# A change to a kernel

A Trainium2 kernel in raw Bass for eight cores. Each change is traced through the code before it is run; then its result is given, and at the end why.

## The inputs

From the reference program:

~~~python
kernel_name = 'mk_seq_postln_d1_jaxref_r8_9bd5e5'
_drawn_inputs = setup_inputs
def setup_inputs(seed: int=0):
    np.random.seed(seed)
    _w = jnp.asarray
    def _L0_attn_setup():
        import jax, jax.numpy as jnp
        import numpy as np
        B, S, E, H = (2, 256, 128, 16)
        D = E // H
        key = jax.random.key(seed)
        k1, k2, k3 = jax.random.split(key, 3)
        x = jax.random.normal(k1, (B, S, E), dtype=jnp.float32)
        lim_qkv = np.sqrt(6.0 / (E + 3 * E)).astype(np.float32)
        lim_out = np.sqrt(6.0 / (E + E)).astype(np.float32)
        w_qkv = jax.random.uniform(k2, (E, 3 * E), jnp.float32, -lim_qkv, lim_qkv)
        w_out = jax.random.uniform(k3, (E, E), jnp.float32, -lim_out, lim_out)
        return {'x': x, 'w_qkv': w_qkv, 'w_out': w_out}
    _L0_attn_in = _L0_attn_setup()
    def _L0_ffn_setup():
        import jax, jax.numpy as jnp
        import numpy as np
        E, H, I, K = (8, 128, 256, 2)
        B, S = (4, 256)
        key = jax.random.key(seed)
        k1, k2, k3, k4 = jax.random.split(key, 4)
        x = jax.random.normal(k1, (B, S, H), dtype=jnp.float32)
        router_w = jax.random.uniform(k2, (E, H), dtype=jnp.float32, minval=-1.0, maxval=1.0) / np.sqrt(H).astype(np.float32)
        w13 = jax.random.normal(k3, (E, H, 2 * I), dtype=jnp.float32) * 0.02
        w2 = jax.random.normal(k4, (E, I, H), dtype=jnp.float32) * 0.02
        return {'x': x, 'router_w': router_w, 'w13': w13, 'w2': w2}
    _L0_ffn_in = _L0_ffn_setup()
    _d = {'L0_attn_x': _L0_attn_in['x'], 'L0_attn_w_qkv': _L0_attn_in['w_qkv'], 'L0_attn_w_out': _L0_attn_in['w_out'], 'L0_ffn_router_w': _L0_ffn_in['router_w'], 'L0_ffn_w13': _L0_ffn_in['w13'], 'L0_ffn_w2': _L0_ffn_in['w2']}
    _x0 = _d['L0_attn_x']
    _d['L0_attn_x'] = jax.random.normal(jax.random.fold_in(jax.random.key(seed), 1), (4, 1024, 128), dtype=_x0.dtype)
    del _x0
    return _d
def setup_inputs(seed=0):
    import zlib
    import numpy as np
    out = dict(_drawn_inputs(seed))
    spreads = {}
    factors = {'L0_ffn_router_w': 8.0, 'L0_ffn_w13': 8.0, 'L0_ffn_w2': 8.0}
    for name, (base, spread) in spreads.items():
        noise = np.random.default_rng([zlib.crc32(name.encode()), seed]).standard_normal(out[name].shape)
        drawn = base * np.exp(spread * noise) if base else spread * noise
        out[name] = jnp.asarray(drawn.astype(out[name].dtype))
    for name, factor in factors.items():
        out[name] = (out[name] * factor).astype(out[name].dtype)
    return out
~~~

## The kernel

This version passes the check below. Parts that the changes do not touch are left out, as marked.

~~~python
from contextlib import ExitStack
import concourse.bass as bass
from concourse import mybir
F32 = mybir.dt.float32
BF16 = mybir.dt.bfloat16
F32R = mybir.dt.float32r
U32 = mybir.dt.uint32
ALU = mybir.AluOpType
ACT = mybir.ActivationFunctionType
AX_X = mybir.AxisListType.X
CORES = 8
P = 128
B, S, E = 4, 1024, 128
H, D = 16, 8
OWN = B * S // CORES
BANK = 512
GROUPS = 2
G = OWN // GROUPS
GT = G // P
KEY_TILES = S // P
PAIRS = H // 2
PGS = GROUPS * PAIRS
QH = 4
QUADS = GROUPS * H // QH
KT = 2
PER_PAIR = KEY_TILES // KT
PER_QUAD = 2 * PER_PAIR
ENTRIES = PGS * PER_PAIR
SCALE = float(D) ** -0.5
EPS = 1e-5
PARTS = 2
Q_PART = [0, 0, 1]
K_PART = [0, 1, 0]
TERMS = len(Q_PART)
STRIDE = TERMS + 1
SLOT = STRIDE * D
SLOTS = P // SLOT
DEPTH = H // SLOTS
SIGNS = 4
ROW_GROUPS = [(1, 2), (2, 4)]
AHEAD = 8
TURN_AFTER = 0
IDLE_STEP, IDLE_MORE = 6, 3
IDLE_FROM = 0
LATE_AT = [1, 2, 3, 5, 6]
TURN_OUT = 5
IDLE_UNTIL = 8
IDLE_COLS = 256
UNITS = 2 * GT
LAG = 2
PBUF = 4
IDLE_AGAIN, IDLE_END, IDLE_LAST = ENTRIES - AHEAD - LAG, ENTRIES - 4, 2
VCOLS = 32
NX, NI = 8, 256
FIRST_SHARES = 2
TAKEN = 2
BLOCKS = NI // P
STEPS = GROUPS * NX
DLAG = 4
HBUF = 6
SILUS = 4
SLAG = 2
NORMS = 2 * GROUPS * GT
MINUS_ONES = -1.0058441162109375
def slot_of(pair):
    return (0, 2, 2, 0)[pair % 4], pair // 2
def head_columns():
    head_at = {}
    for pair in range(PAIRS):
        slot, at = slot_of(pair)
        for head in range(2):
            head_at[at, slot + head] = 2 * pair + head
    depths = [(0, 1), *ROW_GROUPS]
    return [head_at[at, slot] * D + d for first, last in depths for slot in range(SLOTS) for d in range(D) for at in range(first, last)]
def rows_of_heads():
    signs = [[0.0] * SIGNS for _ in range(P)]
    for slot in range(SLOTS):
        signs[slot * SLOT + TERMS][3] = -1.0
        for d in range(D):
            for t in range(TERMS):
                row = slot * SLOT + d * STRIDE + t
                signs[row][0] = -float(Q_PART[t])
                signs[row][2] = -float(K_PART[t])
    return signs
LATE = [("q", 0), ("k", 0), ("k", 1), ("v", 0), ("v", 1)]
LATE_PARTS = 3
def fill_order():
    fills = []
    for n in range(-AHEAD, ENTRIES):
        if n >= 0:
            fills.append(("scores", n))
        if n + AHEAD < ENTRIES:
            fills.append(("maxima", n + AHEAD))
    return fills
FILLS = fill_order()
FILL_OF = {fill: i for i, fill in enumerate(FILLS)}
BUFFERS = 3
def buffer_of(kind, n):
    return (FILL_OF[kind, n] + BUFFERS - 1) % BUFFERS
def fill_before(kind, n):
    i = FILL_OF[kind, n] - BUFFERS
    return FILLS[i] if i >= 0 else None
def turn_step(pg):
    return (pg + 1) * UNITS - AHEAD + TURN_AFTER
def pair_turned_at(n):
    return [pg for pg in range(PGS) if turn_step(pg) == n]
def need(engine, semaphore, count):
    if count > 0:
        engine.wait_ge(semaphore, count)
def post_ln_block(nc, head_rows, xT, xres, w_qkv, w_out, router_t, w13, w2, out):
    share_scratch = nc.dram_tensor("share_scratch", (GROUPS, NX * GT, P), F32).ap()
    with ExitStack() as ctx:
        def sb(name, shape, dt=F32):
            return ctx.enter_context(nc.sbuf_tensor(name, shape, dt))
        def bank(name, columns=BANK):
            return ctx.enter_context(nc.psum_tensor(name, [P, columns], F32))
        def sem(name):
            return ctx.enter_context(nc.semaphore(name))
        ident = sb("ident", [P, P])
        ident_r = sb("ident_r", [P, P], F32R)
        minus_half = sb("minus_half", [P, NORMS])
# ... lines 122 to 129 left out
        w13_hi = sb("w13_hi", [P, NX, 2 * NI], F32R)
        w13_lo = sb("w13_lo", [P, NX, 2 * NI], F32R)
        w2_sb = sb("w2_sb", [P, NX, BLOCKS, E])
        w13_in = sb("w13_in", [P, WBUF, 2 * NI])
        zero_sb = sb("zero_sb", [P, IDLE_COLS], BF16)
        signs_sb = sb("signs_sb", [P, SIGNS])
        unread = sb("unread", [P, 1])
        QX = sb("QX", [P, DEPTH, OWN], F32R)
        KX = sb("KX", [P, DEPTH, S], F32R)
        VX = sb("VX", [P, KEY_TILES, H, VCOLS])
        probs = sb("probs", [P, PBUF, QH, G])
        maxima = sb("maxima", [P, 2, 2, 2, GT])
        row_max = sb("row_max", [P, 2, 2, GT])
        shift_sb = sb("shift_sb", [2 * GT, P], F32R)
        oT_sb = sb("oT_sb", [P, 2, P])
        inv_sum = sb("inv_sum", [P, QH, GT])
        att_sb = sb("att_sb", [P, GROUPS, GT, E])
        attT_sb = sb("attT_sb", [P, G])
        xres_sb = sb("xres_sb", [P, GROUPS, GT, E])
        res_sb = sb("res_sb", [P, GT, E])
        stats = sb("stats", [P, NORMS, 6])
        moment = sb("moment", [P, NORMS, 2])
        var = sb("var", [P, 2, NORMS])
        x1_sb = sb("x1_sb", [P, GT, E])
        x1T_sb = sb("x1T_sb", [P, G])
        x1T_hi = sb("x1T_hi", [P, GROUPS, G], F32R)
# ... lines 156 to 168 left out
        xT_sb = early.enter_context(nc.sbuf_tensor("xT_sb", [P, S], F32))
        q_parts = early.enter_context(nc.sbuf_tensor("q_parts", [P, PARTS, OWN], F32R))
        k_parts = early.enter_context(nc.sbuf_tensor("k_parts", [P, PARTS, S], F32R))
# ... lines 172 to 176 left out
        psO = bank("psO")
        psM = bank("psM")
        psB = [wide[buffer_of("scores", ENTRIES - BUFFERS + i)] for i in range(BUFFERS)]
        psY = [psO[:, g * G:(g + 1) * G] for g in range(GROUPS)]
        y_turned_in = [[psM[:, t * P:(t + 1) * P] for t in range(GT)], [psB[(STEPS - 3 + t) % BUFFERS][:, 0:P] for t in range(GT)]]
        qk_in, v_in, signs_in = sem("qk_in"), sem("v_in"), sem("signs_in")
        weights_cleared, rows_spread = sem("weights_cleared"), sem("rows_spread")
        x_in = [sem(f"x_in{i}") for i in range(2)]
        weights_in, xres_in = sem("weights_in"), sem("xres_in")
        experts_in = [sem(f"experts_in{e}") for e in range(NX)]
        w_high, w_split = sem("w_high"), sem("w_split")
        ident_step, ident_ready, ident_rounded = sem("ident_step"), sem("ident_ready"), sem("ident_rounded")
        constants_ready, vx_ready = sem("constants_ready"), sem("vx_ready")
        zero_ready = sem("zero_ready")
        projected, lifted, first_laid = sem("projected"), sem("lifted"), sem("first_laid")
        late_projected, late_read = sem("late_projected"), sem("late_read")
        q_cleared, kx_cleared = sem("q_cleared"), sem("kx_cleared")
        part_high, part_low = sem("part_high"), sem("part_low")
        k_rows_in, q_rows_in = ([sem(f"{name}_rows_in{i}") for i in range(len(ROW_GROUPS))] for name in "kq")
        keys_scored, max_done, row_max_ready = sem("keys_scored"), sem("max_done"), sem("row_max_ready")
        max_turned = sem("max_turned")
        shift_copied, shift_in = sem("shift_copied"), sem("shift_in")
        scores_ready, exp_done, pv_done = sem("scores_ready"), sem("exp_done"), sem("pv_done")
        out_copied, out_turned, normalized = sem("out_copied"), sem("out_turned"), sem("normalized")
        att_turned, attT_ready, proj_ready = sem("att_turned"), sem("attT_ready"), sem("proj_ready")
        residual_ready, var_ready, root_ready = sem("residual_ready"), sem("var_ready"), sem("root_ready")
        x1_ready, x1_turned = sem("x1_ready"), sem("x1_turned")
        x1T_ready, x1T_high, x1T_split = sem("x1T_ready"), sem("x1T_high"), sem("x1T_split")
        logits_ready, shifted_ready, ranked_ready, router_exp = sem("logits_ready"), sem("shifted_ready"), sem("ranked_ready"), sem("router_exp")
        gates_ready, shares_turned = sem("gates_ready"), sem("shares_turned")
        shares_copied, shares_stored = sem("shares_copied"), sem("shares_stored")
        shares_in = [[sem(f"shares_in{g}_{piece}") for piece in range(2)] for g in range(GROUPS)]
        dve_step = sem("dve_step")
        gate_ready, up_ready, silu_done, up_used = sem("gate_ready"), sem("up_ready"), sem("silu_done"), sem("up_used")
# ... lines 211 to 213 left out
        FIRST = [(QX[:, 0, :], psO[:, :], 0, 0), (KX[:, 0, 0:BANK], psM[:, :], 1, 0), (KX[:, 0, BANK:S], wide[1][:, 0:BANK], 1, 1)]
        def late_bank(j):
            return (psO, psM, psO, psO, psM)[j]
        def parts_of(i, part):
            kind, half = LATE[i]
            return q_parts[:, part, :] if kind == "q" else k_parts[:, part, half * BANK:(half + 1) * BANK]
        def signs(kind):
            first = 0 if kind == "q" else 2
            return signs_sb[:, first:first + 1], signs_sb[:, first + 1:first + 2]
        part_ready = [part_high, part_low]
        def lay_rows(engine, i, t, tile, parts, part, chunks, laid):
            first, last = ROW_GROUPS[i]
            columns, pitch = parts.shape[2], parts.shape[1] * parts.shape[2]
            rows = tile[t:t + 1, first:first + 1, :].bitcast(F32)
            depths = last - first
            source = parts[first * SLOTS * D:, part, :].bitcast(F32)
            engine.wait_ge(part_ready[part], chunks)
            engine.dma_start(bass.AP(rows.tensor, rows.offset, [[STRIDE * DEPTH * columns, P // STRIDE], [columns, depths], [1, columns]]),
                             bass.AP(source.tensor, source.offset, [[pitch, SLOTS * D * depths], [1, columns]])).then_inc(laid[i], 16)
        def lay_q(engine, i, t):
            lay_rows(engine, i, t, QX, q_parts, Q_PART[t], 1, q_rows_in)
        def lay_k(engine, i, t):
            lay_rows(engine, i, t, KX, k_parts, K_PART[t], LATE_PARTS, k_rows_in)
        Q_TERMS = list(range(TERMS))
        K_TERMS = sorted(range(TERMS), key=lambda t: K_PART[t])
        block = ctx.enter_context(nc.Block())
        @block.sync
        def _(sp):
            sp.dma_start(xT_sb[:, 0:BANK], xT[:, 0:BANK]).then_inc(x_in[0], 16)
            sp.wait_ge(qk_in, 16)
            sp.wait_ge(x_in[0], 16)
            sp.dma_start(xT_sb[:, BANK:S], xT[:, BANK:S]).then_inc(x_in[1], 16)
            sp.dma_start(w_v_sb[:, :], w_qkv[:, 2 * E:3 * E]).then_inc(v_in, 16)
            def load_expert(e):
                sp.dma_start(w13_in[:, e % WBUF, :], w13[e]).then_inc(experts_in[e], 16)
                sp.dma_start(w2_sb[:, e, :, :], w2[e].rearrange("(k p) h -> p k h", p=P)).then_inc(experts_in[e], 16)
            for e in range(2):
                load_expert(e)
            def load_shift(pg):
                g, pair = divmod(pg, PAIRS)
                slot, at = slot_of(pair)
                sp.wait_ge(shift_copied, pg + 1)
                row = slot * SLOT + TERMS
                first = QX[row:row + 1, at:at + 1, g * G:(g + 1) * G].bitcast(F32)
                sp.dma_start(bass.AP(first.tensor, first.offset, [[SLOT * DEPTH * OWN, 2], [P, GT], [1, P]]),
                             shift_sb[:, :].bitcast(F32)).then_inc(shift_in, 16)
            def spread_shares(g):
                sp.wait_ge(shares_copied, g + 1)
                sp.dma_start(share_scratch[g], shares_sb[:, :]).then_inc(shares_stored, 16)
                sp.wait_ge(shares_stored, (g + 1) * 16)
                for piece, (first, last) in enumerate(((0, FIRST_SHARES), (FIRST_SHARES, NX))):
                    row = share_scratch[g:g + 1, first * GT:last * GT, :].rearrange("o r p -> o (r p)")
                    sp.dma_start(share_in[:, g, first:last, :].rearrange("p e t -> p (e t)"),
                                 row.to_broadcast([P, (last - first) * G])).then_inc(shares_in[g][piece], 16)
            sp.wait_ge(kx_cleared, 1)
            sp.wait_ge(q_cleared, 1)
            for t in Q_TERMS:
                lay_q(sp, 0, t)
            for pg in range(PGS):
                load_shift(pg)
                if pg == 0:
                    for t in K_TERMS:
                        if K_PART[t] == 1:
                            lay_k(sp, 0, t)
                    for t in Q_TERMS:
                        lay_q(sp, 1, t)
                if pg == 1:
                    for t in K_TERMS:
                        lay_k(sp, 1, t)
                if pg == 2:
                    for e in range(2, WBUF):
                        load_expert(e)
                if pg == 4:
                    sp.dma_start(wout_sb[:, :], w_out).then_inc(weights_in, 16)
                    sp.dma_start(router_sb[:, :], router_t).then_inc(weights_in, 16)
                    sp.dma_start(xres_sb[:, :, :, :], xres.rearrange("p (g t h) -> p g t h", g=GROUPS, t=GT)).then_inc(xres_in, 16)
                if 3 <= pg < 3 + NX - WBUF:
                    e = WBUF + pg - 3
                    sp.wait_ge(w_split, e - WBUF + 1)
                    load_expert(e)
            for g in range(GROUPS):
                spread_shares(g)
            for g in range(GROUPS):
                sp.wait_ge(out_ready, g + 1)
                sp.dma_start(out[:, g * GT * E:(g + 1) * GT * E].rearrange("p (t h) -> p t h", t=GT),
                             out_sb[:, g, :, :]).then_inc(out_stored, 16)
            sp.wait_ge(out_stored, GROUPS * 16)
        @block.gpsimd
        def _(pool):
            nc.gpsimd.memset(ident[:, :], 0.0).then_inc(ident_step, 1)
            pool.wait_ge(ident_step, 1)
            nc.gpsimd.affine_select(out=ident[:, :], in_=ident[:, :], compare_op=ALU.not_equal, fill=1.0, base=0,
                                    pattern=[[-1, P]], channel_multiplier=1).then_inc(ident_ready, 1)
            nc.gpsimd.memset(KX[:, 1:DEPTH, :].rearrange("p a t -> p (a t)").bitcast(F32), -1.0).then_inc(kx_cleared, 1)
            nc.gpsimd.memset(VX[:, :, :, :], 0.0).then_inc(ident_step, 1)
            pool.wait_ge(ident_step, 2)
# ... lines 310 to 314 left out
            def low_part(i):
                pool.wait_ge(part_high, i + 1)
                pool.wait_ge(late_read, i + 1)
                nc.gpsimd.tensor_tensor(parts_of(i, 1), late_x[:, i, :], parts_of(i, 0).bitcast(F32), ALU.subtract).then_inc(part_low, 1)
            def low_weights(e):
                pool.wait_ge(w_high, e + 1)
                nc.gpsimd.tensor_tensor(w13_lo[:, e, :], w13_in[:, e % WBUF, :], w13_hi[:, e, :].bitcast(F32), ALU.subtract).then_inc(w_split, 1)
            def root(n):
                pool.wait_ge(var_ready, n + 1)
                blocks = slice(n * GT, (n + 1) * GT)
                nc.gpsimd.tensor_tensor(var[:, 0, blocks], moment[:, blocks, 1], minus_half[:, blocks], ALU.pow).then_inc(root_ready, 1)
            def low_tokens(g):
                pool.wait_ge(x1T_high, g + 1)
                nc.gpsimd.tensor_tensor(x1T_lo[:, g, :], x1T_sb[:, :], x1T_hi[:, g, :].bitcast(F32), ALU.subtract).then_inc(x1T_split, 1)
# ... lines 329 to 339 left out
        def _(pe):
            def project(i):
                _, target, which, half = FIRST[i]
                pe.wait_ge(x_in[half], 16)
                nc.tensor.matmul(target, w_rows_sb[:, which, :], xT_sb[:, half * BANK:(half + 1) * BANK],
                                 start=True, stop=True).then_inc(projected, 1)
            for i in range(len(FIRST)):
                pe.wait_ge(rows_spread, FIRST[i][2] + 1)
                project(i)
            def idle_products(count, target, adds=False):
                for _ in range(count):
                    nc.tensor.matmul(target, zero_sb[:, 0:P], zero_sb[:, 0:target.shape[1]], start=not adds, stop=not adds)
            def buffer_free(kind, n):
                former = fill_before(kind, n)
                if former is not None:
                    pe.wait_ge(exp_done if former[0] == "scores" else max_done, former[1] + 1)
            def score_max(m):
                pg, v = divmod(m, UNITS)
                g, pair = divmod(pg, PAIRS)
                half, tile = divmod(v, GT)
                slot, at = slot_of(pair)
                for i, (first, last) in enumerate(ROW_GROUPS):
                    if (g, v) == (0, 0) and pair % 2 == 0 and at == first:
                        pe.wait_ge(k_rows_in[i], TERMS * 16)
                        pe.wait_ge(q_rows_in[i], TERMS * 16)
# ... lines 365 to 367 left out
                target = wide[buffer_of("maxima", m)]
                for head in range(2):
                    rows = slice((slot + head) * SLOT, (slot + head + 1) * SLOT)
                    token = g * G + tile * P
                    last = nc.tensor.matmul(target[:, head * BANK:(head + 1) * BANK], QX[rows, at, token:token + P],
                                            KX[rows, at, half * BANK:(half + 1) * BANK], start=True, stop=True)
                last.then_inc(keys_scored, 1)
            def score(n):
                pg, j = divmod(n, PER_PAIR)
                g, pair = divmod(pg, PAIRS)
                slot, at = slot_of(pair)
                if j == 0:
                    pe.wait_ge(shift_in, (pg + 1) * 16)
                buffer_free("scores", n)
                target = wide[buffer_of("scores", n)]
                for k in range(KT):
                    keys = slice((j * KT + k) * P, (j * KT + k + 1) * P)
                    for head in range(2):
                        rows = slice((slot + head) * SLOT, (slot + head + 1) * SLOT)
                        last = nc.tensor.matmul(target[:, head * BANK + k * G:head * BANK + (k + 1) * G], KX[rows, at, keys],
                                                QX[rows, at, g * G:(g + 1) * G], start=True, stop=True)
                last.then_inc(scores_ready, 1)
            def times_v(n):
                pg, j = divmod(n, PER_PAIR)
                pair = pg % PAIRS
                pe.wait_ge(exp_done, n + 1)
                if j == 0:
                    need(pe, out_copied, pg)
                elif n < IDLE_UNTIL:
                    idle_products(IDLE_MORE, psO[:, pg % 2 * P:(pg % 2 + 1) * P], adds=True)
                elif IDLE_AGAIN <= n < IDLE_END:
                    idle_products(IDLE_LAST, psO[:, pg % 2 * P:(pg % 2 + 1) * P], adds=True)
                for k in range(KT):
                    for head in range(2):
                        for t in range(GT):
                            at = (head * GT + t) * VCOLS
                            last = nc.tensor.matmul(psO[at:at + VCOLS, pg % 2 * P:(pg % 2 + 1) * P], VX[:, j * KT + k, 2 * pair + head, :],
                                                    probs[:, n % PBUF, head * KT + k, t * P:(t + 1) * P],
                                                    start=(j == 0 and k == 0), stop=(j == PER_PAIR - 1 and k == KT - 1))
                last.then_inc(pv_done, 1)
            misc_reader = [(first_laid, 2)]
            def take_misc(reader, count):
                if misc_reader:
                    pe.wait_ge(*misc_reader.pop())
                misc_reader.append((reader, count))
            def project_late(j):
                kind, half = LATE[j]
                if late_bank(j) is psM:
                    take_misc(late_read, j + 1)
                else:
                    pe.wait_ge(*((late_read, 1 if j == 2 else j) if j > 0 else (first_laid, 1)))
                if kind == "v":
                    pe.wait_ge(v_in, 16)
                    pe.wait_ge(x_in[half], 16)
                    tiles = KEY_TILES // 2
                    for u in range(tiles):
                        token = (half * tiles + u) * P
                        last = nc.tensor.matmul(late_bank(j)[:, u * P:(u + 1) * P], xT_sb[:, token:token + P], w_v_sb[:, :], start=True, stop=True)
                else:
                    last = nc.tensor.matmul(late_bank(j)[:, :], w_qk_sb[:, 0 if kind == "q" else 1, :],
                                            xT_sb[:, half * BANK:(half + 1) * BANK], start=True, stop=True)
                last.then_inc(late_projected, 1)
            def turn_max(pg):
                take_misc(shift_copied, pg + 1)
                pe.wait_ge(row_max_ready, pg + 1)
                nc.tensor.transpose(psM[0:2 * GT, 0:P], row_max[:, pg % 2].rearrange("p h t -> p (h t)"), ident[:, :]).then_inc(max_turned, 1)
            def turn_out(i):
                take_misc(normalized, i + 1)
                pe.wait_ge(out_copied, 2 * (i + 1))
                for odd in range(2):
                    last = nc.tensor.transpose(psM[:, odd * P:(odd + 1) * P], oT_sb[:, odd, :], ident[:, :])
                last.then_inc(out_turned, 1)
            def turn_att(g):
                take_misc(attT_ready, g + 1)
                pe.wait_ge(normalized, (g + 1) * QUADS // GROUPS)
                for t in range(GT):
                    last = nc.tensor.transpose(psM[:, t * P:(t + 1) * P], att_sb[:, g, t, :], ident[:, :])
                last.then_inc(att_turned, 1)
            def project_out(g):
                take_misc(residual_ready, g + 1)
                if g == 0:
                    pe.wait_ge(weights_in, 2 * 16)
                for t in range(GT):
                    last = nc.tensor.matmul(psM[:, t * P:(t + 1) * P], attT_sb[:, t * P:(t + 1) * P], wout_sb[:, :], start=True, stop=True)
                last.then_inc(proj_ready, 1)
            def turn_x1(g):
                take_misc(x1T_ready, g + 1)
                pe.wait_ge(x1_ready, g + 1)
                for t in range(GT):
                    last = nc.tensor.transpose(psM[:, t * P:(t + 1) * P], x1_sb[:, t, :], ident[:, :])
                last.then_inc(x1_turned, 1)
            def route(g):
                take_misc(ranked_ready, g + 1)
                for t in range(GT):
                    last = nc.tensor.matmul(psM[:, t * NX:(t + 1) * NX], x1T_sb[:, t * P:(t + 1) * P], router_sb[:, :], start=True, stop=True)
                last.then_inc(logits_ready, 1)
            def turn_shares(g):
                take_misc(shares_copied, g + 1)
                pe.wait_ge(gates_ready, g + 1)
                nc.tensor.transpose(psM[:, 0:P], shares[:, :, :].rearrange("p e t -> p (e t)"), ident[:, :]).then_inc(shares_turned, 1)
            def turn_y():
                take_misc(out_ready, 1)
                pe.wait_ge(y_copied, 1)
                for t in range(GT):
                    nc.tensor.transpose(y_turned_in[0][t], yT_sb[:, t * P:(t + 1) * P], ident[:, :]).then_inc(y_turned, 1)
            def last_down():
                f = STEPS - 1
                pe.wait_ge(h_done, f + 1)
                pe.wait_ge(up_used, f)
                pe.wait_ge(out_copied, PGS)
                for t in range(GT):
                    for blk in range(BLOCKS):
                        nc.tensor.matmul(y_turned_in[1][t], hT[:, f % HBUF, blk, t * P:(t + 1) * P], w2_sb[:, f % NX, blk, :], start=(blk == 0), stop=False)
                pe.wait_ge(y_copied, 2)
                for t in range(GT):
                    nc.tensor.matmul(y_turned_in[1][t], yT_sb[:, t * P:(t + 1) * P], ident[:, :], start=False, stop=True).then_inc(y_turned, 1)
            def three_passes(target, high, low, high_t, low_t):
                nc.tensor.matmul(target, high, high_t, start=True, stop=False)
                nc.tensor.matmul(target, high, low_t, start=False, stop=False)
                return nc.tensor.matmul(target, low, high_t, start=False, stop=True)
            def gate_or_up(f, which):
                g, e = divmod(f, NX)
                tokens = x1T_hi[:, g, :], x1T_lo[:, g, :]
                for blk in range(BLOCKS):
                    cols = slice(which * NI + blk * P, which * NI + (blk + 1) * P)
                    at = which * BANK + blk * G
                    last = three_passes(psB[f % BUFFERS][:, at:at + G], w13_hi[:, e, cols], w13_lo[:, e, cols], *tokens)
                return last
            def gate(f):
                if f % NX == 0:
                    pe.wait_ge(x1T_split, f // NX + 1)
                if f == 0:
                    pe.wait_ge(w_split, NX)
                    pe.wait_ge(max_done, ENTRIES)
                    pe.wait_ge(ident_rounded, 1)
                if f < BUFFERS:
                    pe.wait_ge(exp_done, ENTRIES - BUFFERS + 1 + f)
                need(pe, silu_done, f - BUFFERS + 1)
                gate_or_up(f, 0).then_inc(gate_ready, 1)
            def up(f):
                need(pe, up_used, f - BUFFERS + 1)
                gate_or_up(f, 1).then_inc(up_ready, 1)
            def down(f):
                g, e = divmod(f, NX)
                y_bank = psY[g]
                if e == 0:
                    need(pe, y_copied, g)
                    nc.tensor.matmul(y_bank, ident_r[:, :], x1T_hi[:, g, :], start=True, stop=False)
                    nc.tensor.matmul(y_bank, ident_r[:, :], x1T_lo[:, g, :], start=False, stop=False)
                pe.wait_ge(h_done, f + 1)
                for blk in range(BLOCKS):
                    last = nc.tensor.matmul(y_bank, w2_sb[:, e, blk, :], hT[:, f % HBUF, blk, :], start=False,
                                            stop=(f in (NX - 1, STEPS - 2) and blk == BLOCKS - 1))
                last.then_inc(y_ready, 1)
            for n in range(-AHEAD, ENTRIES + LAG):
                if 0 <= n < ENTRIES:
                    score(n)
                if n + AHEAD < ENTRIES:
                    score_max(n + AHEAD)
                if n + AHEAD in LATE_AT:
                    project_late(LATE_AT.index(n + AHEAD))
                if n == IDLE_FROM:
                    pe.wait_ge(zero_ready, 1)
                    pe.wait_ge(late_read, len(LATE))
                if IDLE_FROM <= n < LAG:
                    idle_products(IDLE_STEP, psO[:, 0:G])
                if n >= LAG:
                    times_v(n - LAG)
                for pg in pair_turned_at(n):
                    if pg == 0:
                        pe.wait_ge(ident_ready, 1)
                    turn_max(pg)
                if PER_QUAD < n < ENTRIES - PER_QUAD and n % PER_QUAD == TURN_OUT or n == LAST_TURN:
                    turn_out(n // PER_QUAD - 1)
                if n == AT_TURN:
                    turn_att(0)
                if n == AT_PROJECT:
                    project_out(0)
                if n == AT_X1:
                    turn_x1(0)
                if n == AT_ROUTE:
                    route(0)
                if n == AT_SHARES:
                    turn_shares(0)
# ... lines 552 to 578 left out
        def _(act):
# ... lines 580 to 589 left out
            def lift_first(i):
                if i == 0:
                    act.wait_ge(signs_in, 16)
                act.wait_ge(projected, i + 1)
                scale, bias = signs("q" if i == 0 else "k")
                nc.scalar.activation(lift[:, i, :], FIRST[i][1], ACT.Identity, scale=scale, bias=bias).then_inc(lifted, 1)
            def read_late(j):
                kind, half = LATE[j]
                act.wait_ge(late_projected, j + 1)
                if kind == "v":
                    tiles = KEY_TILES // 2
                    act.wait_ge(vx_ready, 1)
                    nc.scalar.copy(VX[:, half * tiles:(half + 1) * tiles, :, 0:D],
                                   late_bank(j)[:, :].rearrange("p (u h d) -> p u h d", u=tiles, d=D)).then_inc(late_read, 1)
                else:
                    nc.scalar.copy(parts_of(j, 0), late_bank(j)[:, :]).then_inc(part_high, 1)
                    nc.scalar.copy(late_x[:, j, :], late_bank(j)[:, :]).then_inc(late_read, 1)
            def high_weights(e):
                act.wait_ge(experts_in[e], 2 * 16)
                nc.scalar.copy(w13_hi[:, e, :], w13_in[:, e % WBUF, :]).then_inc(w_high, 1)
            def exponentiate(n):
                act.wait_ge(scores_ready, n + 1)
                need(act, pv_done, n - PBUF + 1)
                nc.scalar.activation(probs[:, n % PBUF].rearrange("p h t -> p (h t)"), wide[buffer_of("scores", n)][:, :], ACT.Exp, scale=SCALE).then_inc(exp_done, 1)
            def copy_shift(pg):
                act.wait_ge(max_turned, pg + 1)
                need(act, shift_in, pg * 16)
                nc.scalar.copy(shift_sb[:, :], psM[0:2 * GT, 0:P]).then_inc(shift_copied, 1)
            def copy_out(pg):
                act.wait_ge(pv_done, (pg + 1) * PER_PAIR)
                need(act, out_turned, pg // 2)
                nc.scalar.copy(oT_sb[:, pg % 2, :], psO[:, pg % 2 * P:(pg % 2 + 1) * P]).then_inc(out_copied, 1)
            def copy_attT(g):
                act.wait_ge(att_turned, g + 1)
                need(act, proj_ready, g)
                nc.scalar.copy(attT_sb[:, :], psM[:, 0:G]).then_inc(attT_ready, 1)
            def copy_x1T(g):
                act.wait_ge(x1_turned, g + 1)
                need(act, logits_ready, g)
                need(act, x1T_split, g)
                nc.scalar.copy(x1T_sb[:, :], psM[:, 0:G]).then_inc(x1T_ready, 1)
                act.wait_ge(x1T_ready, g + 1)
                nc.scalar.copy(x1T_hi[:, g, :], x1T_sb[:, :]).then_inc(x1T_high, 1)
            def router_exps(g):
                act.wait_ge(shifted_ready, g + 1)
                nc.scalar.activation(prob[:, :, :], prob[:, :, :], ACT.Exp).then_inc(router_exp, 1)
            def copy_shares(g):
                act.wait_ge(shares_turned, g + 1)
                need(act, shares_stored, g * 16)
                nc.scalar.copy(shares_sb[:, :], psM[0:NX * GT, 0:P]).then_inc(shares_copied, 1)
            for i in range(len(FIRST)):
                lift_first(i)
            for n in range(-AHEAD, ENTRIES):
                for pg in pair_turned_at(n - 1):
                    copy_shift(pg)
                    if pg == 0:
                        act.wait_ge(kx_cleared, 1)
                        for t in K_TERMS:
                            if K_PART[t] == 0:
                                lay_k(act, 0, t)
                if n >= 0:
                    exponentiate(n)
                if n % PER_PAIR == LAG - 1 and n > PER_PAIR:
                    copy_out(n // PER_PAIR - 1)
                if n + AHEAD in LATE_AT:
                    read_late(LATE_AT.index(n + AHEAD))
                if n % 4 == 0 and 0 < n // 4 <= NX:
                    high_weights(n // 4 - 1)
                if n == 3:
                    act.wait_ge(ident_ready, 1)
                    nc.scalar.copy(ident_r[:, :], ident[:, :]).then_inc(ident_rounded, 1)
                if n == AT_TURN:
                    copy_attT(0)
                if n == AT_ROUTE:
                    router_exps(0)
            nc.scalar.activation(unread[:, :], zero_sb[:, 0:1], ACT.Silu)
            copy_out(PGS - 1)
            def silu(f):
                act.wait_ge(gate_ready, f + 1)
                need(act, h_done, f - SILUS + 1)
                nc.scalar.activation(silu_sb[:, f % SILUS].rearrange("p b t -> p (b t)"), psB[f % BUFFERS][:, 0:BANK], ACT.Silu).then_inc(silu_done, 1)
            def copy_y(g):
                act.wait_ge(y_ready, (g + 1) * NX - g)
                need(act, y_turned, g * GT)
                nc.scalar.copy(yT_sb[:, :], psY[g]).then_inc(y_copied, 1)
            for f in range(STEPS):
                silu(f)
# ... lines 677 to 688 left out
        def _(dve):
            nc.vector.memset(zero_sb[:, :], 0.0).then_inc(zero_ready, 1)
            nc.vector.memset(w_rows_sb[:, :, :], 0.0).then_inc(weights_cleared, 1)
            def lay_first(i):
                rows, source, _, _ = FIRST[i]
                dve.wait_ge(lifted, i + 1)
                nc.vector.tensor_tensor(rows, source, lift[:, i, :].bitcast(F32), ALU.add).then_inc(first_laid, 1)
            nc.vector.memset(QX[:, 1:DEPTH, :].rearrange("p a t -> p (a t)").bitcast(F32), 0.0).then_inc(q_cleared, 1)
            for i in range(2):
                lay_first(i)
            def find_max(m):
                pg, v = divmod(m, UNITS)
                half, tile = divmod(v, GT)
                dve.wait_ge(keys_scored, m + 1)
                nc.vector.tensor_reduce(maxima[:, pg % 2, half, :, tile], wide[buffer_of("maxima", m)][:, :].rearrange("p (h k) -> p h k", h=2),
                                        AX_X, ALU.max).then_inc(max_done, 1)
            def join_max(pg):
                dve.wait_ge(max_done, (pg + 1) * UNITS)
                need(dve, max_turned, pg - 1)
                nc.vector.tensor_reduce(row_max[:, pg % 2], maxima[:, pg % 2].rearrange("p f h t -> p h t f"), AX_X, ALU.max).then_inc(row_max_ready, 1)
            made = [0]
            def step(instruction):
                instruction.then_inc(dve_step, 1)
                made[0] += 1
            def settle():
                dve.wait_ge(dve_step, made[0])
            def link(instruction):
                step(instruction)
                settle()
            def normalize(i):
                g, quad = divmod(i, QUADS // GROUPS)
                turned = psM[:, 0:G].rearrange("p (h t c) -> p h t c", t=GT, c=VCOLS)
                dve.wait_ge(out_turned, i + 1)
                link(nc.vector.reciprocal(inv_sum[:, :, :], turned[:, :, :, D]))
                heads = att_sb[:, g, :, quad * QH * D:(quad + 1) * QH * D].rearrange("p t (h d) -> p h t d", d=D)
                nc.vector.tensor_tensor(heads, turned[:, :, :, 0:D], inv_sum[:, :, :].unsqueeze(3).to_broadcast([P, QH, GT, D]),
                                        ALU.mult).then_inc(normalized, 1)
            def statistics(n, src, t):
                step(nc.vector.bn_stats(stats[:, n * GT + t, :], src))
            def moments(n):
                settle()
                for block in range(n * GT, (n + 1) * GT):
                    last = nc.vector.bn_aggr(moment[:, block, :], stats[:, block, :])
                step(last)
            def add_eps(n):
                settle()
                variances = moment[:, n * GT:(n + 1) * GT, 1]
                nc.vector.tensor_scalar(variances, variances, EPS, None, ALU.add).then_inc(var_ready, 1)
            def inverse_root(n):
                blocks = slice(n * GT, (n + 1) * GT)
                dve.wait_ge(root_ready, n + 1)
                inverse, factor = (var[:, m, blocks] for m in range(2))
                link(nc.vector.tensor_tensor(factor, inverse, inverse, ALU.mult))
                link(nc.vector.scalar_tensor_tensor(out=factor, in0=factor, scalar=-0.5, in1=moment[:, blocks, 1], op0=ALU.mult, op1=ALU.mult))
                link(nc.vector.scalar_tensor_tensor(out=inverse, in0=factor, scalar=1.5, in1=inverse, op0=ALU.add, op1=ALU.mult))
            def residual(g):
                dve.wait_ge(proj_ready, g + 1)
                if g == 0:
                    dve.wait_ge(xres_in, 16)
                nc.vector.tensor_tensor(res_sb[:, :, :], psM[:, 0:G].rearrange("p (t h) -> p t h", t=GT), xres_sb[:, g], ALU.add).then_inc(residual_ready, 1)
            def residual_statistics(g, t):
                dve.wait_ge(residual_ready, g + 1)
                statistics(g, res_sb[:, t, :], t)
            def norm1(g):
                need(dve, x1_turned, g)
                for t in range(GT):
                    n = g * GT + t
                    last = nc.vector.tensor_scalar(x1_sb[:, t, :], res_sb[:, t, :], moment[:, n, 0:1], var[:, 0, n:n + 1],
                                                   ALU.subtract, ALU.mult)
                last.then_inc(x1_ready, 1)
            def rank_logits(g):
                dve.wait_ge(logits_ready, g + 1)
                for t in range(GT):
                    last = nc.vector.max(ranked[:, t, :], psM[:, t * NX:(t + 1) * NX])
                link(last)
                nc.vector.tensor_tensor(prob[:, :, :], ranked[:, :, :], ranked[:, :, 0:1].to_broadcast([P, GT, NX]),
                                        ALU.subtract).then_inc(shifted_ready, 1)
                for t in range(GT):
                    last = nc.vector.max_index(ranked_at[:, t, :], ranked[:, t, :], psM[:, t * NX:(t + 1) * NX])
                last.then_inc(ranked_ready, 1)
            def keep_x1T():
                dve.wait_ge(x1_turned, 1)
                nc.vector.tensor_copy(x1T_sb[:, :], psM[:, 0:G]).then_inc(x1T_ready, 1)
                dve.wait_ge(x1T_ready, 1)
                nc.vector.tensor_copy(x1T_hi[:, 0, :], x1T_sb[:, :]).then_inc(x1T_high, 1)
            def keep_shares():
                dve.wait_ge(shares_turned, 1)
                nc.vector.tensor_copy(shares_sb[:, :], psM[0:NX * GT, 0:P]).then_inc(shares_copied, 1)
            def mark_taken(g):
                if g == 0:
                    dve.wait_ge(constants_ready, 1)
                dve.wait_ge(ranked_ready, g + 1)
                link(nc.vector.tensor_copy(taken_at[:, :, :], ranked_at[:, :, 0:TAKEN]))
                for t in range(GT):
                    last = nc.vector.tensor_tensor(taken[:, t], taken_at[:, t, :].unsqueeze(2).to_broadcast([P, TAKEN, NX]),
                                                   expert[:, :].unsqueeze(1).to_broadcast([P, TAKEN, NX]), ALU.is_equal)
                step(last)
            def share(g):
                dve.wait_ge(router_exp, g + 1)
                total, pair, inverse = (weight[:, k] for k in range(3))
                nc.vector.tensor_tensor(pair, prob[:, :, 0], prob[:, :, 1], ALU.add)
# ... lines 790 to 831 left out
            def up_times(f):
                dve.wait_ge(silu_done, f + 1)
                dve.wait_ge(up_ready, f + 1)
                silu = silu_sb[:, f % SILUS]
                nc.vector.tensor_tensor(silu, psB[f % BUFFERS][:, BANK:2 * BANK].rearrange("p (b t) -> p b t", b=BLOCKS), silu, ALU.mult).then_inc(up_used, 1)
            def share_times(f):
                g, e = divmod(f, NX)
                if e in (0, FIRST_SHARES):
                    dve.wait_ge(shares_in[g][0 if e == 0 else 1], 16)
                dve.wait_ge(up_used, f + 1)
                need(dve, y_ready, f - HBUF + 1)
                nc.vector.tensor_tensor(hT[:, f % HBUF], silu_sb[:, f % SILUS], share_in[:, g, e, :].unsqueeze(1).to_broadcast([P, BLOCKS, G]),
                                        ALU.mult).then_inc(h_done, 1)
            def norm2(g):
                dve.wait_ge(y_turned, (g + 1) * GT)
                for t in range(GT):
                    n = (GROUPS + g) * GT + t
                    last = nc.vector.tensor_scalar(out_sb[:, g, t, :], y_turned_in[g][t], moment[:, n, 0:1], var[:, 0, n:n + 1],
                                                   ALU.subtract, ALU.mult)
                last.then_inc(out_ready, 1)
            def statistics2(g):
                for t in range(GT):
                    dve.wait_ge(y_turned, g * GT + (t + 1 if g else GT))
                    statistics(GROUPS + g, y_turned_in[g][t], t)
                moments(GROUPS + g)
                add_eps(GROUPS + g)
# ... lines 858 to 885 left out
WBUF = 4
AT_TURN = ENTRIES // GROUPS + 14
AT_PROJECT = AT_TURN + 1
AT_X1 = ENTRIES - AHEAD + 1
AT_ROUTE = AT_X1 + 1
LAST_TURN = AT_X1 + 3
AT_SHARES = AT_X1 + 4
def kernel(L0_attn_x, L0_attn_w_qkv, L0_attn_w_out, L0_ffn_router_w, L0_ffn_w13, L0_ffn_w2):
# ... lines 894 to 919 left out
    args = [nc.dram_tensor(n, in_maps[0][n].shape, mybir.dt.from_np(in_maps[0][n].dtype), kind="ExternalInput").ap() for n in names]
    out = nc.dram_tensor("out", (P, GROUPS * GT * E), F32, kind="ExternalOutput").ap()
# ... lines 922 to 926 left out
~~~

## The check

Each version is built for the chip and then run in the instruction-level simulator with its race detector on. The run must end, and the outputs must be finite and agree with the reference within bounds. A version can fail by a data race, a semaphore race, a deadlock, NaN or inf, wrong values, a read of memory that it has not written, or a refusal by the build. The simulator fills memory that was never written with NaN and refuses most reads of bytes that still belong to an earlier tile.

## Change 1, to the kernel above

~~~diff
--- before.py
+++ after.py
@@ -39,7 +39,7 @@
 SIGNS = 4
 ROW_GROUPS = [(1, 2), (2, 4)]
 AHEAD = 8
-TURN_AFTER = 0
+K_ROWS_AT = -3
 IDLE_STEP, IDLE_MORE = 6, 3
 IDLE_FROM = 0
 LATE_AT = [1, 2, 3, 5, 6]
@@ -100,10 +100,6 @@
 def fill_before(kind, n):
     i = FILL_OF[kind, n] - BUFFERS
     return FILLS[i] if i >= 0 else None
-def turn_step(pg):
-    return (pg + 1) * UNITS - AHEAD + TURN_AFTER
-def pair_turned_at(n):
-    return [pg for pg in range(PGS) if turn_step(pg) == n]
 def need(engine, semaphore, count):
     if count > 0:
         engine.wait_ge(semaphore, count)
@@ -139,8 +135,7 @@
         VX = sb("VX", [P, KEY_TILES, H, VCOLS])
         probs = sb("probs", [P, PBUF, QH, G])
         maxima = sb("maxima", [P, 2, 2, 2, GT])
-        row_max = sb("row_max", [P, 2, 2, GT])
-        shift_sb = sb("shift_sb", [2 * GT, P], F32R)
+        row_max = sb("row_max", [P, 2, 2, GT], F32R)
         oT_sb = sb("oT_sb", [P, 2, P])
         inv_sum = sb("inv_sum", [P, QH, GT])
         att_sb = sb("att_sb", [P, GROUPS, GT, E])
@@ -194,8 +189,7 @@
         part_high, part_low = sem("part_high"), sem("part_low")
         k_rows_in, q_rows_in = ([sem(f"{name}_rows_in{i}") for i in range(len(ROW_GROUPS))] for name in "kq")
         keys_scored, max_done, row_max_ready = sem("keys_scored"), sem("max_done"), sem("row_max_ready")
-        max_turned = sem("max_turned")
-        shift_copied, shift_in = sem("shift_copied"), sem("shift_in")
+        shift_in = sem("shift_in")
         scores_ready, exp_done, pv_done = sem("scores_ready"), sem("exp_done"), sem("pv_done")
         out_copied, out_turned, normalized = sem("out_copied"), sem("out_turned"), sem("normalized")
         att_turned, attT_ready, proj_ready = sem("att_turned"), sem("attT_ready"), sem("proj_ready")
@@ -252,11 +246,15 @@
             def load_shift(pg):
                 g, pair = divmod(pg, PAIRS)
                 slot, at = slot_of(pair)
-                sp.wait_ge(shift_copied, pg + 1)
+                sp.wait_ge(row_max_ready, pg + 1)
                 row = slot * SLOT + TERMS
                 first = QX[row:row + 1, at:at + 1, g * G:(g + 1) * G].bitcast(F32)
-                sp.dma_start(bass.AP(first.tensor, first.offset, [[SLOT * DEPTH * OWN, 2], [P, GT], [1, P]]),
-                             shift_sb[:, :].bitcast(F32)).then_inc(shift_in, 16)
+                column = row_max[:, pg % 2].bitcast(F32)
+                for head in range(2):
+                    for t in range(GT):
+                        sp.dma_start(bass.AP(first.tensor, first.offset + head * SLOT * DEPTH * OWN + t * P, [[DEPTH * OWN, 1], [1, P]]),
+                                     bass.AP(column.tensor, column.offset + head * GT + t, [[2 * 2 * GT, P], [1, 1]]),
+                                     allow_slow_non_contiguous=True).then_inc(shift_in, 16)
             def spread_shares(g):
                 sp.wait_ge(shares_copied, g + 1)
                 sp.dma_start(share_scratch[g], shares_sb[:, :]).then_inc(shares_stored, 16)
@@ -377,7 +375,7 @@
                 g, pair = divmod(pg, PAIRS)
                 slot, at = slot_of(pair)
                 if j == 0:
-                    pe.wait_ge(shift_in, (pg + 1) * 16)
+                    pe.wait_ge(shift_in, (pg + 1) * 2 * GT * 16)
                 buffer_free("scores", n)
                 target = wide[buffer_of("scores", n)]
                 for k in range(KT):
@@ -427,12 +425,10 @@
                     last = nc.tensor.matmul(late_bank(j)[:, :], w_qk_sb[:, 0 if kind == "q" else 1, :],
                                             xT_sb[:, half * BANK:(half + 1) * BANK], start=True, stop=True)
                 last.then_inc(late_projected, 1)
-            def turn_max(pg):
-                take_misc(shift_copied, pg + 1)
-                pe.wait_ge(row_max_ready, pg + 1)
-                nc.tensor.transpose(psM[0:2 * GT, 0:P], row_max[:, pg % 2].rearrange("p h t -> p (h t)"), ident[:, :]).then_inc(max_turned, 1)
             def turn_out(i):
                 take_misc(normalized, i + 1)
+                if i == 0:
+                    pe.wait_ge(ident_ready, 1)
                 pe.wait_ge(out_copied, 2 * (i + 1))
                 for odd in range(2):
                     last = nc.tensor.transpose(psM[:, odd * P:(odd + 1) * P], oT_sb[:, odd, :], ident[:, :])
@@ -533,10 +529,6 @@
                     idle_products(IDLE_STEP, psO[:, 0:G])
                 if n >= LAG:
                     times_v(n - LAG)
-                for pg in pair_turned_at(n):
-                    if pg == 0:
-                        pe.wait_ge(ident_ready, 1)
-                    turn_max(pg)
                 if PER_QUAD < n < ENTRIES - PER_QUAD and n % PER_QUAD == TURN_OUT or n == LAST_TURN:
                     turn_out(n // PER_QUAD - 1)
                 if n == AT_TURN:
@@ -611,10 +603,6 @@
                 act.wait_ge(scores_ready, n + 1)
                 need(act, pv_done, n - PBUF + 1)
                 nc.scalar.activation(probs[:, n % PBUF].rearrange("p h t -> p (h t)"), wide[buffer_of("scores", n)][:, :], ACT.Exp, scale=SCALE).then_inc(exp_done, 1)
-            def copy_shift(pg):
-                act.wait_ge(max_turned, pg + 1)
-                need(act, shift_in, pg * 16)
-                nc.scalar.copy(shift_sb[:, :], psM[0:2 * GT, 0:P]).then_inc(shift_copied, 1)
             def copy_out(pg):
                 act.wait_ge(pv_done, (pg + 1) * PER_PAIR)
                 need(act, out_turned, pg // 2)
@@ -640,13 +628,11 @@
             for i in range(len(FIRST)):
                 lift_first(i)
             for n in range(-AHEAD, ENTRIES):
-                for pg in pair_turned_at(n - 1):
-                    copy_shift(pg)
-                    if pg == 0:
-                        act.wait_ge(kx_cleared, 1)
-                        for t in K_TERMS:
-                            if K_PART[t] == 0:
-                                lay_k(act, 0, t)
+                if n == K_ROWS_AT:
+                    act.wait_ge(kx_cleared, 1)
+                    for t in K_TERMS:
+                        if K_PART[t] == 0:
+                            lay_k(act, 0, t)
                 if n >= 0:
                     exponentiate(n)
                 if n % PER_PAIR == LAG - 1 and n > PER_PAIR:
@@ -704,7 +690,7 @@
                                         AX_X, ALU.max).then_inc(max_done, 1)
             def join_max(pg):
                 dve.wait_ge(max_done, (pg + 1) * UNITS)
-                need(dve, max_turned, pg - 1)
+                need(dve, shift_in, (pg - 1) * 2 * GT * 16)
                 nc.vector.tensor_reduce(row_max[:, pg % 2], maxima[:, pg % 2].rearrange("p f h t -> p h t f"), AX_X, ALU.max).then_inc(row_max_ready, 1)
             made = [0]
             def step(instruction):
~~~

### Trace

1. The diff, hunk by hunk.
- Constants: `TURN_AFTER` goes and `K_ROWS_AT = -3` comes. `turn_step` and `pair_turned_at` go.
- `row_max` becomes F32R and `shift_sb` goes. Semaphores `max_turned` and `shift_copied` go.
- `load_shift`: waits on `row_max_ready` and issues four DMAs from `row_max` columns into QX, each adding 16 to `shift_in`.
- `score`: waits for `shift_in` at `(pg + 1) * 2 * GT * 16`.
- PE: `turn_max` and its calls go. `turn_out(0)` gains the `ident_ready` wait.
- ACT: `copy_shift` goes. `lay_k(act, 0, t)` moves to `n == K_ROWS_AT`.
- DVE: `join_max` waits for `shift_in` at `(pg - 1) * 2 * GT * 16`.

2. Sizes. OWN = 4·1024/8 = 512, G = 256, GT = 2, UNITS = 4, KEY_TILES = 8, PER_PAIR = 4, PGS = 16, ENTRIES = 64. One load gives 4·16 = 64, so `score` waits 64, 128, ..., 1024, and `join_max(pg)` waits 64·(pg-1). Totals agree: 16 loads give 1024.

3. Do the new access patterns name the right bytes? `row_max` holds 2·2·2 = 8 elements per partition, and the source step is `2 * 2 * GT` = 8, one row. Its offset within a half is `head * GT + t`, matching the output order "p h t". The source takes 128 partitions, one element each. The destination starts at row `slot * SLOT + TERMS`; SLOT = 32, so head 1 lands 32 partitions further through `head * SLOT * DEPTH * OWN`, and t adds 128 columns. Each destination is one partition with 128 contiguous elements. Both sides are SBUF, dim 0 steps one row, and both are viewed as F32, so no cast is asked of the SP queue. 128 four-byte pieces are far below the 65,535 descriptor limit. The addresses are right.

4. Does F32R in `row_max` alter the values? The old path rounded at the copy into F32R `shift_sb`; now the `tensor_reduce` with max writes F32R. The shift is still an F32R value. Max sums nothing. Nothing printed shows another reader of `row_max`. No fault found here.

5. Are the moved K rows still ready? `lay_rows` with part 0 waits `part_high` at 3. ACT increments it in `read_late(0..2)`, at n+8 = 1, 2, 3, so n = -7, -6, -5, all earlier on ACT's own stream. The old place was `pair_turned_at(n - 1)` with step 4-8 = -4, so n = -3 too. `K_PART` has 0 at t = 0 and 2, and SP lays t = 1: 48 in total, as `score_max` waits. Closed.

6. Removed PE work. `misc_reader` goes from `late_read` 5 after `project_late(4)` to `turn_out(0)` at n = 13, which waits for it before overwriting psM. The first printed transposes through `ident` are there, behind the new `ident_ready` wait; ACT's copy to `ident_r` has its own. Closed.

7. Could the new waits form a cycle? `join_max(pg)` needs load pg-2. Load pg-2 needs `row_max_ready` pg-1, from an earlier `join_max`. SP's other waits, such as `part_low` 3 and `w_split`, do not depend on a later shift than the one already issued: at pg = 6 the wait is `w_split` 4, from ACT's `high_weights(3)` at n = 16, whose scores need shifts up to pg 4. No cycle appears in the printed lines. DVE's main loop, where `join_max` is called, is left out.

8. What limits the loads in flight? The removed line was `need(act, shift_in, pg * 16)` in `copy_shift(pg)`. Before, load pg needed `shift_copied` pg+1, which needed all of loads 0..pg-1 landed. Thus one load at a time used `shift_in`.

Now load pg needs only `row_max_ready` pg+1, and `join_max(pg)` waits for 64·(pg-1), nominally loads 0..pg-2. Load pg-1 is not covered. Does something else order it?

9. First trip. `join_max(0)` and `join_max(1)` have counts ≤ 0, so `need` emits no wait. They need `max_done` 4 and 8, from `score_max(0..7)`, issued at n = -8..-1. `score(0)`, with the first `shift_in` wait, comes at n = 0. So `row_max_ready` can reach 2 with no part of load 0 landed. SP between load 0 and load 1 issues `lay_k` and `lay_q`, which wait on `part_low` and `part_high`, never on `shift_in`. Eight shift DMAs may be outstanding.

PE then waits `shift_in` ≥ 64. Three DMAs of load 0 plus one of load 1, or mixtures of single engine increments, can reach 64.

10. Middle trip, pg = 5. Load 6 needs `join_max(6)`, whose last maximum is m = 27, issued at n = 19, before `score(20)` with the wait for load 5. The buffer of maxima 27 was last filled, three fills earlier, by scores 18, of pg 4; `exp_done` 19 therefore orders loads only up to 4. `join_max(6)` waits 320, again loads 0..4. Load 5 is unordered with load 6, and PE's wait for 384 can be met by either. At the end, pg = 14, load 15 stands likewise against load 14, with the wait at 960.

11. Does issue from the one SP queue save it? The Trainium skill's DMA page says completion is not FIFO per issuing engine, and that with two DMAs in flight on one semaphore the lower wait can pass before the earlier transfer has landed; it asks for a semaphore per in-flight slot. Four DMAs of one load sharing the sum would be harmless alone, since the full sum needs all four. Two loads are not.

12. Consequences. `score` may read QX row 3 of a slot before one shift lands, and `join_max(pg)`, whose wait of 64·(pg-1) can be met by load pg-1's increments, may overwrite `row_max[:, pg % 2]` while load pg-2 still reads it. Those data hazards follow from the ambiguous count.

13. Weighing. Addresses, the K rows and the psM chain hold. The fault that stands is `shift_in`: increments of consecutive loads are unordered and can meet each other's thresholds, at `join_max(2)` and `score(0)` already. It lies in the order relation whatever the timing; the stale read or overwrite follows only on some schedules. A semaphore race is forecast. The remaining doubt is whether the detector credits same-queue order.

Verdict before the run: it fails with a semaphore race (chance of passing: 10 in 100).

### Result

The version failed with a semaphore race.

~~~text
SemaphoreRace: SP (I-83) increments semaphore 141:shift_in from 64 to 80 and is not ordered after PE (I-310)'s wait for it >= 64, which can be met by SP (I-70) (incremented it to 16), SP (I-71) (incremented it to 32), SP (I-72) (incremented it to 48), SP (I-73) (incremented it to 64) and also by SP (I-71) (incremented it to 32), SP (I-72) (incremented it to 48), SP (I-73) (incremented it to 64) and this update: on hardware the wait may pass after either.
~~~

## Trying a fix

Steps 8 to 11 already found this fault. SP's I-70 to I-73 are load 0's four DMAs, taking `shift_in` to 64; I-83, the first of load 1, takes it to 80 and can replace I-70 under PE I-310's wait for 64. Each parity of `pg` needs its own semaphore.

~~~diff
--- before.py
+++ after.py
@@ -190,5 +190,5 @@
         k_rows_in, q_rows_in = ([sem(f"{name}_rows_in{i}") for i in range(len(ROW_GROUPS))] for name in "kq")
         keys_scored, max_done, row_max_ready = sem("keys_scored"), sem("max_done"), sem("row_max_ready")
-        shift_in = sem("shift_in")
+        shift_in = [sem(f"shift_in{i}") for i in range(2)]
         scores_ready, exp_done, pv_done = sem("scores_ready"), sem("exp_done"), sem("pv_done")
         out_copied, out_turned, normalized = sem("out_copied"), sem("out_turned"), sem("normalized")
@@ -255,5 +255,5 @@
                         sp.dma_start(bass.AP(first.tensor, first.offset + head * SLOT * DEPTH * OWN + t * P, [[DEPTH * OWN, 1], [1, P]]),
                                      bass.AP(column.tensor, column.offset + head * GT + t, [[2 * 2 * GT, P], [1, 1]]),
-                                     allow_slow_non_contiguous=True).then_inc(shift_in, 16)
+                                     allow_slow_non_contiguous=True).then_inc(shift_in[pg % 2], 16)
             def spread_shares(g):
                 sp.wait_ge(shares_copied, g + 1)
@@ -376,5 +376,5 @@
                 slot, at = slot_of(pair)
                 if j == 0:
-                    pe.wait_ge(shift_in, (pg + 1) * 2 * GT * 16)
+                    pe.wait_ge(shift_in[pg % 2], (pg // 2 + 1) * 2 * GT * 16)
                 buffer_free("scores", n)
                 target = wide[buffer_of("scores", n)]
@@ -691,5 +691,5 @@
             def join_max(pg):
                 dve.wait_ge(max_done, (pg + 1) * UNITS)
-                need(dve, shift_in, (pg - 1) * 2 * GT * 16)
+                need(dve, shift_in[pg % 2], pg // 2 * 2 * GT * 16)
                 nc.vector.tensor_reduce(row_max[:, pg % 2], maxima[:, pg % 2].rearrange("p f h t -> p h t f"), AX_X, ALU.max).then_inc(row_max_ready, 1)
             made = [0]
~~~

Load pg now shares its semaphore only with load pg-2. `join_max(pg)` waits for all 64 increments of load pg-2 before `row_max_ready` releases load pg, so the later increments follow those that PE's wait counted. Each semaphore ends at 8 * 64 = 512. The same wait protects the reused half of `row_max`. One semaphore more is still one fewer than before the change. Left-out uses and a hidden second fault are the remaining risks. Chance of passing: 88 in 100.

The patched version passed the check.

The pass confirms that the order now holds, though not on a chip, where the patched version was not run. The patch cures the fault: two consecutive loads may still overlap, and no part of the change is given up. The forecast's "shares its semaphore only with load pg-2" is false: the eight loads of one parity share it, and `join_max` orders each after the one before. The printed lines show no other place to mend.

## Why change 1 failed

The deciding rule is the message's: an increment that the wait did not count must be ordered after the wait or after the increments that the wait counted. Before the change, `need(act, shift_in, pg * 16)` in `copy_shift` gave that order.

The Trainium skill's DMA page agrees: completion is not FIFO per issuing engine. A chip could therefore read an old QX shift row (not run).

The trace in hindsight. Steps 8 and 9 decided it: the first found the lost wait of `copy_shift`, and the second gave the very pair, load 0 against load 1 at the wait for 64.

The result settles step 13's doubt: issue from the one SP queue did not spare the version the report. Step 12's second hazard, `join_max(2)` overwriting `row_max` while load 0 reads it, is absent from the patched version, where that wait counts load 0's parity alone. Step 7 leaned on left-out lines for DVE's main loop and for the calls of `low_weights`.

To carry over. When a change removes a staging buffer between a producer and DMAs, check whether the removed copy's wait kept one load in flight on the completion semaphore. If two loads can now overlap, test whether the later load's increments can meet the earlier load's count.
